# A change to a kernel

A Trainium2 kernel in raw Bass. Each change is traced through the code before it is run; then its result is given, and at the end why.

## The inputs

The reference program's inputs, by name, type and shape:

~~~text
x: float32 [6250, 128]
src: int32 [106250]
dst: int32 [106250]
edge_attr_128: float32 [106250, 128]
L0_gnn_phm_rule: float32 [4, 4, 4]
L0_gnn_W: float32 [4, 32, 32]
L0_gnn_bias: float32 [128]
L0_gnn_beta: float32 []
L1_gnn_W: float32 [128, 128]
L1_gnn_a: float32 [64]
~~~

## The kernel

This version passes the check below. Parts that the changes do not touch are left out, as marked.

~~~python
import concourse.bass as bass
from concourse import mybir
from contextlib import ExitStack
F32 = mybir.dt.float32
BF16 = mybir.dt.bfloat16
I32 = mybir.dt.int32
ALU = mybir.AluOpType
ACT = mybir.ActivationFunctionType
P = 128
def sweep(eng, count, unroll, stages, reach=2, until=None):
    def static_step(s):
        for lag, stage in stages:
            if 0 <= s - lag < count:
                stage(s - lag, (s - lag) % unroll, (s - lag) // unroll)
    turns = (count - 1) // unroll
    first = -(-(max(lag for lag, _ in stages) + reach) // unroll)
    for s in range(first * unroll):
        static_step(s)
    with eng.Fori(first, turns) as i:
        for u in range(unroll):
            for lag, stage in stages:
                stage(i * unroll + (u - lag), (u - lag) % unroll, i if u >= lag else i - 1)
    for s in range(turns * unroll, until or count + max(lag for lag, _ in stages)):
        static_step(s)
def straight(count, stages):
    for s in range(count + max(lag for lag, _ in stages)):
        for lag, stage in stages:
            if 0 <= s - lag < count:
                stage(s - lag)
def apart(eng):
    eng.nop(nofuse=True)
def later(item, n):
    return not isinstance(item, int) or item >= n
def gnn_kernel(nc, x_in, src_in, dst_in, ea_in, rule_in, w0_in, bias_in, beta_in, w1_in, a_in, out):
    N, D = x_in.shape
    E = src_in.shape[0]
    PH = rule_in.shape[0]
    DB = D // PH
    HD = a_in.shape[0] // 2
    H = D // HD
    GB = 4
    GE = GB * P
    RING = 8
    NG = -(-E // (GE * RING)) * RING
    NB = NG * GB
    CT = -(-NB // P)
    FULL = E // P
    NT = -(-N // P)
    LAST = N - (NT - 1) * P
    NBAT = -(-NT // GB)
    TW = D + 2 * H
    IN_BANK = 3
    BIG = 2.0 ** 126
    NOWHERE = -100000
    EPS = 1e-5
    WIN = GE
    HALF = RING // 2
    OFF = 512
    WXB = 4
    DVE_SLOTS = (1, 3)
    WGT = 4
    HRING = 4
    assert NT % GB == 1 and (NBAT - 1) % WXB == 0 and WGT == WXB and NG % RING == 0
    ctx = ExitStack()
    with ctx:
        def sb(name, shape, dt=F32):
            return ctx.enter_context(nc.sbuf_tensor(name, shape, dt))
        def sem(name):
            return ctx.enter_context(nc.semaphore(name))
        def sems(name, n):
            return [sem(f"{name}{i}") for i in range(n)]
        h_dram = nc.dram_tensor("h_dram", [N, D], F32, kind="Internal").ap()
        wx_dram = nc.dram_tensor("wx_dram", [N + WIN, TW], F32, kind="Internal").ap()
        flag_dram = nc.dram_tensor("flag_dram", [NB * P + P], BF16, kind="Internal").ap()
        blk_dram = nc.dram_tensor("blk_dram", [2, CT * P], I32, kind="Internal").ap()
        ident = sb("ident", [P, P])
        beta_ident = sb("beta_ident", [P, P])
        iota_i = sb("iota_i", [P, P], I32)
        iota_f = sb("iota_f", [P, P])
# ... lines 80 to 82 left out
        head_pick = sb("head_pick", [P, H])
        neg_ident = sb("neg_ident", [P, P])
        junk = sb("junk", [1, 1])
        zero_row = sb("zero_row", [1, WIN], BF16)
        beta = sb("beta", [P, 1])
        bias_all = sb("bias_all", [P, D])
# ... lines 89 to 119 left out
        FIN = 4
        pos = sb("pos", [P, 2, GE])
        elu_e = sb("elu_e", [P, 2, GE])
        fin = sb("fin", [P, 2, GE])
        def over(buffer):
            flat = buffer[:, :, :] if len(buffer.shape) == 3 else buffer[:, :, :, :].rearrange("p a b c -> p a (b c)")
            return flat.rearrange("p a b -> p (a b)")[:, 0:CT * P].rearrange("p (t e) -> p t e", e=P)
        acc = sb("acc", [P, 2, N + WIN])
        msg = sb("msg", [P, RING, GB, TW])
        meta_g = sb("meta_g", [P, RING, 2 * GB], I32)
        flags = sb("flags", [P, 2, HALF * GE + 1], BF16)
        window = sb("window", [P, RING, GB, H])
        seg_max = sb("seg_max", [P, 2, GE])
        diff = sb("diff", [P, 2, GE])
        drop = sb("drop", [P, RING])
        scale = sb("scale", [P, RING])
        carried = sb("carried", [P, 2])
        wgt = sb("wgt", [P, WGT, GB, D])
        prod = sb("prod", [P, 2, GB, D])
        onehot = sb("onehot", [P, RING, GB, P])
        onehotT = sb("onehotT", [P, 2, GE])
        log_rows = msg[:, :, :, :].rearrange("p r b t -> p (r b t)")
        res = onehot[:, 0:FIN, :, :].rearrange("p s b d -> p s (b d)")
        above = wgt[:, :, :, :].rearrange("p s b d -> p s (b d)")
        logit_v = sb("logit_v", [P, GB * H])
        logit = sb("logit", [P, WGT, GB * H])
        logit_d = sb("logit_d", [P, 2, GB * H])
        dst_i, prev_i, src_i = (over(b).bitcast(I32) for b in (pos, elu_e, fin))
        dst_f, src_f, start_f = (over(b) for b in (aggT, hT, seg_max))
        sums = ctx.enter_context(nc.psum_tensor("sums", [P, 2, 2, WIN], F32))
        row_psum = sums[:, 1, 0, :]
        wgt_psum = sums[:, 1, 1, :]
        head_wgt = sums[:, 1, 0, 0:GB * H]
        head_run = sums[0:H, 1, 1, :]
        banks = ctx.enter_context(nc.psum_tensor("banks", [P, 4, GE], F32))
        bank = [banks[:, i, :] for i in range(4)]
        own_sums, spare_sums = sums[:, 0, :, :], banks[:, 0:2, :]
        iota_psum = bank[3][:, 0:P]
        LDX = 5
        const_ready = sem("const_ready")
        self_pool = sem("self_pool")
        pads_in = sem("pads_in")
        edges_in = sem("edges_in")
        weights_in = sem("weights_in")
        x_loaded = sems("x_loaded", LDX)
        node_pad = sem("node_pad")
        setup_dve = sem("setup_dve")
        base_found = sem("base_found")
        key_rows = sem("key_rows")
        dst_rows = sem("dst_rows")
        src_rows = sem("src_rows")
        table_T = sem("table_T")
        table_out = sem("table_out")
        flags_made = sem("flags_made")
        blk_made = sem("blk_made")
        tables_stored = sem("tables_stored")
        blk_loaded = sem("blk_loaded")
        a_made = sem("a_made")
        aug_psum = sem("aug_psum")
        aug_ready = sem("aug_ready")
        phm_ready = sem("phm_ready")
        beta_ready = sem("beta_ready")
        measured = sem("measured")
        normed = sem("normed")
# ... lines 184 to 214 left out
        def layer_sems(k):
            return dict(
# ... lines 217 to 223 left out
                headed=sem(f"headed{k}"),
                added=sem(f"added{k}"),
                scanned=sem(f"scanned{k}"),
                dropped=sem(f"dropped{k}"),
                shifted=sem(f"shifted{k}"),
                unturned=sem(f"unturned{k}"),
                weighed=sem(f"weighed{k}"),
                onehots=sem(f"onehots{k}"),
                onehotsT=sem(f"onehotsT{k}"),
                spread=sem(f"spread{k}"),
# ... lines 234 to 241 left out
        L0, L1 = layer_sems(0), layer_sems(1)
        NE_DMA = 9
        W_DMA = 3 + 2 * PH + H
        self_res = sem("self_res")
        packed_ready = sem("packed_ready")
        def sweep_edges(eng, stages, until=None):
            sweep(eng, NG, RING, stages, reach=RING, until=until)
        def extent(b):
            return (1, LAST) if b == NBAT - 1 else (GB, P)
        def last(stage, back, **where):
            g = NG - 1 - back
            stage(g, g % RING, g // RING, **where)
        block = ctx.enter_context(nc.Block())
        def offsets(eng, g):
            word = eng.value_load(packed[0:1, bass.ds(g, 1)], min_val=0, max_val=(WIN - P) * (1 + OFF + OFF * OFF))
            parts = (word % OFF, word // OFF % OFF, word // (OFF * OFF))
            return [0] + [nc.s_assert_within(eng.snap(x), 0, WIN - P, skip_runtime_bounds_check_because=
                                             "9 bits each, made by a min with WIN - P") for x in parts]
        @block.sync
        def _(sp):
            def rows(flat, lo, n):
                return flat[lo:lo + n * P].rearrange("(c e) -> c e", e=P)
# ... lines 264 to 312 left out
            def store_h(b, u, use):
                sp.wait_ge(ln0_h[u], use + 1)
                if isinstance(b, int) and b == NBAT - 1:
                    sp.dma_start(h_dram[b * GE:N, :], wgt[0:LAST, u, 0, :]).then_inc(h_stored[u], 16)
                else:
                    sp.dma_start(h_dram[bass.ds(b * GE, GE), :].rearrange("(t p) d -> p t d", p=P),
                                 wgt[:, u, :, :]).then_inc(h_stored[u], 16)
            sweep(sp, NBAT, WXB, [(0, store_h)])
            def load_lists(g, s, use, k):
                half = slice(s, s + HALF)
                if later(g, RING):
                    sp.wait_ge(k["onehots"], g - (RING - HALF))
                    apart(sp)
                    if k is L0:
# ... lines 327 to 334 left out
            def load_flags(g, s, k, rows):
                if later(g, RING):
                    sp.wait_ge(k["dropped"], g - (RING - HALF))
                    apart(sp)
                run = flag_dram[bass.ds(g * GE, HALF * GE + 1)].rearrange("(a e) -> a e", a=1)
                sp.dma_start(flags[0:rows, s // HALF, :], run.to_broadcast([rows, HALF * GE + 1])
                             ).then_inc(k["flagged"][s // HALF], 16)
            def load0(g, s, use):
# ... lines 343 to 346 left out
                if isinstance(g, int) and (g + 1) * GE > E:
# ... lines 348 to 353 left out
                    if rest > 0:
                        sp.dma_start(msg[0:rest, s, whole, 0:D], ea_in[E - rest:E, :]).then_inc(L0["loaded"][s], 16)
                else:
                    sp.dma_start(msg[:, s, :, 0:D],
# ... lines 358 to 360 left out
            def flags0(g, s, use):
                if s % HALF == 0:
                    load_flags(g, s, L0, P)
            sp.wait_ge(pads_stored, 16)
            sweep_edges(sp, [(0, load0), (1, flags0)])
            sp.wait_ge(L0["onehots"], NG)
            for q in range(HRING):
                sp.wait_ge(L0["gathered"][q], 64 * (NG // HRING))
            load_lists(0, 0, 0, L1)
            def store_wx(b, u, use):
                sp.wait_ge(mid_wx, b + 1)
                if isinstance(b, int) and b == NBAT - 1:
                    sp.dma_start(wx_dram[b * GE:N, :], msg[0:LAST, u, 0, :]).then_inc(wx_stored[u], 16)
                else:
                    sp.dma_start(wx_dram[bass.ds(b * GE, GE), :].rearrange("(t p) d -> p t d", p=P),
                                 msg[:, u, :, :]).then_inc(wx_stored[u], 16)
            sweep(sp, NBAT, WXB, [(0, store_wx)])
            sp.wait_ge(packed_ready, 1)
            def load1(g, s, use):
                if s % HALF == 0 and later(g, 1):
                    load_lists(g, s, use, L1)
                if isinstance(g, int) and g == 0:
                    for u in range(WXB):
                        sp.wait_ge(wx_stored[u], 16 * ((NBAT - 1 - u) // WXB + 1))
                if later(g, RING):
                    sp.wait_ge(L1["targets"], g - (RING - 1))
                first = sp.value_load(blk_row[0:1, 1, bass.ds(g * GB, 1)], min_val=0, max_val=N - 1)
                offset = offsets(sp, g)
                for b in range(GB):
                    sp.dma_start(window[:, s, b, :], wx_dram[bass.ds(first + offset[b], P), D + H:TW]).then_inc(L1["windowed"][s], 16)
            def flags1(g, s, use):
                if s % HALF == 0:
                    load_flags(g, s, L1, H)
            sweep_edges(sp, [(0, load1), (2, flags1)])
            def store_out(b):
                t, r = extent(b)
                sp.wait_ge(fin_out, b + 1)
                if t == 1:
                    sp.dma_start(out[b * GE:N, :], res[0:r, b % FIN, 0:D]).then_inc(out_stored[b % FIN], 16)
                else:
                    sp.dma_start(out[b * GE:(b + 1) * GE, :].rearrange("(t p) d -> p t d", p=P),
                                 res[:, b % FIN, :].rearrange("p (t d) -> p t d", d=D)).then_inc(out_stored[b % FIN], 16)
# ... lines 403 to 405 left out
        def loads0(g):
            if (g + 1) * GE <= E:
                return 1
            left = max(E - g * GE, 0)
            return (left >= P) + (left % P > 0)
        @block.gpsimd
        def _(pool):
# ... lines 413 to 441 left out
            pool.memset(spare[:, :], 1.0).then_inc(self_pool, 1)
            pool.memset(zero_row[:, :], 0.0).then_inc(self_pool, 1)
            pool.memset(msg[:, :, :, :], 0.0).then_inc(self_pool, 1)
            pool.wait_ge(self_pool, 17)
            pool.memset(junk[:, :], 0.0).then_inc(const_ready, 1)
            def batch_numbers(b, u, done):
                n = 1 if isinstance(b, int) and b == NBAT - 1 else GB
                apart(pool)
                pool.tensor_copy(norm_b[:, u, :, 0:n], norm[:, :, bass.ds(b * GB, n)]).then_inc(done, 1)
            def numbers0(b, u, use):
                if later(b, WXB):
                    pool.wait_ge(ln0_h[u], use)
                batch_numbers(b, u, ln0_numbers)
            def residual(b, u, use):
                if u not in DVE_SLOTS:
                    pool.wait_ge(ln0_h[u], use + 1)
                    apart(pool)
                    last = isinstance(b, int) and b == NBAT - 1
                    t = GB if not last else 1
                    tiles = nodes[:, bass.ds(b * GB, t), :] if not last else nodes[:, b * GB:b * GB + 1, :]
                    pool.tensor_tensor(tiles, tiles, wgt[:, u, 0:t, :], ALU.add).then_inc(ln0_sum[u], 1)
            pool.wait_ge(normed, 1)
            sweep(pool, NBAT, WXB, [(0, numbers0), (2, residual)])
            for u in range(WXB):
                pool.wait_ge(h_stored[u], 16 * ((NBAT - 1 - u) // WXB + 1))
            def gather0(g, s, use):
                pool.wait_ge(L0["listed"][s // HALF], 16 * (use + 1))
                if later(g, HRING):
                    pool.wait_ge(L0["lifted"], g - (HRING - 1))
                apart(pool)
                for b in range(GB):
                    pool.indirect_dma_start(hg[:, s % HRING, b, :], None, h_dram,
                                            bass.IndirectOffsetOnAxis(ap=meta_g[:, s, b:b + 1], axis=0)
                                            ).then_inc(L0["gathered"][s % HRING], 16)
# ... lines 476 to 480 left out
            def add_bias(b):
                t = 1 if b == NBAT - 1 else GB
                tiles = nodes[:, b * GB:b * GB + t, :]
                pool.tensor_tensor(tiles, tiles, bias_all[:, :].rearrange("p (a d) -> p a d", a=1).to_broadcast([P, t, D]),
                                   ALU.add).then_inc(bias_added, 1)
            straight(NBAT, [(0, add_bias)])
            def near0(b):
                w = LAST if b == NBAT - 1 else GE
                seed = ring_h[:, b % HRING, 0:w]
                pool.wait_ge(mid_seed, b + 1)
                if b >= 2:
                    pool.wait_ge(mid_lifted, b - 1)
                pool.tensor_tensor(diff[:, b % 2, 0:w], acc[:, 1, b * GE:b * GE + w], seed, ALU.mult).then_inc(mid_near, 1)
                pool.wait_ge(mid_near, b + 1)
                pool.tensor_tensor(seed, acc[:, 0, b * GE:b * GE + w], seed, ALU.mult).then_inc(mid_quot, 1)
            straight(NBAT, [(0, near0)])
            def gather1(g, s, use):
                pool.wait_ge(L1["listed"][s // HALF], 16 * (use + 1))
                if later(g, RING):
                    pool.wait_ge(L1["multiplied"], g - (RING - 1))
                apart(pool)
                for b in range(GB):
                    pool.indirect_dma_start(msg[:, s, b, :], None, wx_dram,
                                            bass.IndirectOffsetOnAxis(ap=meta_g[:, s, b:b + 1], axis=0)
                                            ).then_inc(L1["gathered"][s], 16)
            for u in range(WXB):
                pool.wait_ge(wx_stored[u], 16 * ((NBAT - 1 - u) // WXB + 1))
            sweep_edges(pool, [(0, gather1)])
            def residual_sum(b):
                if b % 2:
                    pool.wait_ge(fin_above, b // 2 + 1)
                    tiles = above[:, b % FIN, :].rearrange("p (t d) -> p t d", d=D)
                    pool.tensor_tensor(tiles, tiles, nodes[:, b * GB:(b + 1) * GB, :], ALU.add).then_inc(fin_sum, 1)
            straight(NBAT, [(0, residual_sum)])
        @block.scalar
        def _(act):
            def h0(b, u, use):
                if u not in DVE_SLOTS:
                    act.wait_ge(ln0_numbers, b + 1)
                    if later(b, WXB):
                        act.wait_ge(h_stored[u], 16 * use)
                        act.wait_ge(ln0_sum[u], use)
                    apart(act)
                    for t in range(1 if isinstance(b, int) and b == NBAT - 1 else GB):
                        ins = act.activation(wgt[:, u, t, :], nodes[:, bass.ds(b * GB + t, 1), :].rearrange("p a d -> p (a d)"),
                                             ACT.Relu, bias=norm_b[:, u, 1, t:t + 1], scale=norm_b[:, u, 0, t:t + 1])
                    ins.then_inc(ln0_h[u], 1)
# ... lines 528 to 537 left out
            def logs(b):
                if b < RING:
                    return onehot[:, b, :, :].rearrange("p b n -> p (b n)")
                return log_rows[:, (b - RING) * GE:(b - RING + 1) * GE]
            def merge(g, s, use, k, read_out, where=own_sums):
                if not (isinstance(g, int) and g == 0):
                    node = act.value_load(blk_row[0:1, 1, bass.ds(g * GB, 1)], min_val=0, max_val=N - 1)
                act.wait_ge(k["summed"], g + 1)
                if isinstance(g, int) and g == 0:
                    if read_out is not None:
                        act.wait_ge(read_out, NBAT)
                    act.activation(acc[:, :, 0:WIN], where, ACT.Copy).then_inc(k["merged"], 1)
                    return
                act.wait_ge(k["factored"], g + 1)
                act.wait_ge(k["merged"], g)
                apart(act)
                act.activation(carried[:, :], acc[:, :, bass.ds(node, 1)].rearrange("p k a -> p (k a)"), ACT.Copy,
                               scale=scale[:, s:s + 1]).then_inc(k["acts"], 1)
                act.wait_ge(k["acts"], g)
                apart(act)
                act.activation(acc[:, 0, bass.ds(node, 1)], where[:, 0, 0:1], ACT.Identity,
                               bias=carried[:, 0:1])
                act.activation(acc[:, 1, bass.ds(node, 1)], where[:, 1, 0:1], ACT.Identity,
                               bias=carried[:, 1:2])
                act.activation(acc[:, :, bass.ds(node + 1, WIN - 1)], where[:, :, 1:WIN], ACT.Copy
                               ).then_inc(k["merged"], 1)
            act.wait_ge(weights_in, 16 * W_DMA)
            act.wait_ge(blk_loaded, 16)
            for u in range(WXB):
                if u not in DVE_SLOTS:
                    act.wait_ge(ln0_sum[u], (NBAT - 1 - u) // WXB + 1)
            def weigh0(g, s, use):
                act.wait_ge(L0["unturned"], g + 1)
                if later(g, WGT):
                    act.wait_ge(L0["summed"], g - (WGT - 1))
                act.activation(wgt[:, s % WGT, :, :], bank[2][:, :].rearrange("p (b d) -> p b d", b=GB), ACT.Exp)
                if later(g, 1):
                    act.wait_ge(L0["multiplied"], g)
                act.activation(wgt_psum, bank[2][:, :], ACT.Exp).then_inc(L0["weighed"], 1)
                act.wait_ge(L0["dropped"], g + 1)
                act.activation(scale[:, s:s + 1], drop[:, s:s + 1], ACT.Exp).then_inc(L0["factored"], 1)
            def merge0(g, s, use):
                merge(g, s, use, L0, None)
            def lift0(g, s, use):
                turn = 2 * use + (s >= HRING)
                act.wait_ge(L0["gathered"][s % HRING], 64 * (turn + 1))
                if later(g, 1):
                    act.wait_ge(L0["added"], g)
                act.activation(row_psum, ring_h[:, s % HRING, :], ACT.Copy).then_inc(L0["lifted"], 1)
            sweep_edges(act, [(5, merge0), (0, lift0), (3, weigh0)], until=NG + 4)
            act.activation(spare[:, :], spare[:, :], ACT.Ln)
            last(merge0, 0)
            act.wait_ge(L0["merged"], NG)
            def log0(b):
                w = LAST if b == NBAT - 1 else GE
                act.activation(logs(b)[:, 0:w], acc[:, 1, b * GE:b * GE + w], ACT.Ln).then_inc(mid_log, 1)
            def seed0(b):
                w = LAST if b == NBAT - 1 else GE
                act.wait_ge(mid_log, b + 1)
                if b >= HRING:
                    act.wait_ge(mid_out, b - HRING + 1)
                act.activation(ring_h[:, b % HRING, 0:w], logs(b)[:, 0:w], ACT.Exp, scale=-1.0).then_inc(mid_seed, 1)
            def lift_near0(b):
                w = LAST if b == NBAT - 1 else GE
                act.wait_ge(mid_near, b + 1)
                if b >= HRING:
                    act.wait_ge(mid_agg, b - HRING + 1)
                act.activation(bank[b % HRING][:, 0:w], diff[:, b % 2, 0:w], ACT.Copy).then_inc(mid_lifted, 1)
            for b in range(HRING):
                log0(b)
            for b in range(HRING):
                seed0(b)
            for b in range(HRING - 1):
                lift_near0(b)
            for b in range(HRING, NBAT):
                log0(b)
            lift_near0(HRING - 1)
# ... lines 615 to 620 left out
            def h1(b):
                if b >= 2:
                    act.wait_ge(mid_hT_psum, b - 1)
                for t in range(1 if b == NBAT - 1 else GB):
                    n = b * GB + t
                    ins = act.activation(hn[:, b % 2, t, :], nodes[:, n, :], ACT.Relu,
                                         bias=norm[:, 1, n:n + 1], scale=norm[:, 0, n:n + 1])
                ins.then_inc(mid_h, 1)
            straight(NBAT, [(0, h1)])
            def weigh1(g, s, use):
                act.wait_ge(L1["shifted"], g + 1)
                if later(g, 1):
                    act.wait_ge(L1["multiplied"], g)
                act.activation(head_wgt, logit_d[:, s % 2, :], ACT.Exp).then_inc(L1["headed"], 1)
                if later(g, WGT):
                    act.wait_ge(L1["summed"], g - (WGT - 1))
                act.activation(wgt[:, s % WGT, :, :].rearrange("p b (h d) -> p (b h) d", h=H),
                               logit_d[:, s % 2, :].rearrange("p (k a) -> p k a", a=1).to_broadcast([P, GB * H, HD]),
                               ACT.Exp).then_inc(L1["weighed"], 1)
                act.activation(scale[:, s:s + 1], bank[3][:, 64 + s:65 + s], ACT.Exp).then_inc(L1["factored"], 1)
            def spread1(g, s, use):
                act.wait_ge(L1["onehotsT"], g + 1)
                if later(g, 2):
                    act.wait_ge(L1["targets"], g - 1)
                act.activation(onehotT[:, s % 2, :], bank[0][:, :], ACT.Copy).then_inc(L1["spread"], 1)
            def merge1(g, s, use, where=own_sums):
                merge(g, s, use, L1, mid_agg, where)
            sweep_edges(act, [(5, weigh1), (1, spread1), (7, merge1)], until=NG + 2)
            last(weigh1, 2)
            last(merge1, 4)
            last(weigh1, 1)
            last(merge1, 3, where=spare_sums)
            last(merge1, 2)
            last(weigh1, 0)
            last(merge1, 1, where=spare_sums)
            last(merge1, 0)
            def elu(b):
                t, r = extent(b)
                y = ring_h[0:r, b % HRING, 0:t * D]
                below = bank[b % HRING][0:r, 0:t * D]
                act.wait_ge(fin_y, b + 1)
                if b % 2:
                    if b >= FIN:
                        act.wait_ge(fin_out, b - FIN + 1)
                    act.activation(above[0:r, b % FIN, 0:t * D], y, ACT.Relu).then_inc(fin_above, 1)
                act.activation(below, y, ACT.Relu, scale=-1.0).then_inc(fin_neg, 1)
                act.wait_ge(fin_neg, b + 1)
                act.activation(below, below, ACT.Exp, scale=-1.0).then_inc(fin_exp, 1)
            straight(NBAT, [(0, elu)])
        @block.vector
        def _(dve):
            dve.memset(nodes[:, NT - 1, :], 0.0).then_inc(node_pad, 1)
            links = [0]
            def link(ins):
                links[0] += 1
                ins.then_inc(setup_dve, 1)
                dve.wait_ge(setup_dve, links[0])
            def statistics(b):
                apart(dve)
                for t in range(1 if isinstance(b, int) and b == NBAT - 1 else GB):
                    ins = dve.bn_stats(stats[:, bass.ds(b * GB + t, 1), :].rearrange("p a k -> p (a k)"),
                                       nodes[:, bass.ds(b * GB + t, 1), :].rearrange("p a d -> p (a d)"))
                ins.then_inc(measured, 1)
# ... lines 684 to 715 left out
            link(dve.tensor_tensor(start_f[:, :, :], dst_i[:, :, :], prev_i[:, :, :], ALU.not_equal))
            dve.tensor_scalar(flag_b[:, :, :], start_f[:, :, :], -BIG, None, ALU.mult).then_inc(flags_made, 1)
            dve.tensor_tensor(dst_f[:, :, :], dst_f[:, :, :], blk_f[:, :, 2:3].to_broadcast([P, CT, P]), ALU.subtract
                              ).then_inc(key_rows, 1)
# ... lines 720 to 727 left out
            def h0(b, u, use):
                if u in DVE_SLOTS:
# ... lines 730 to 742 left out
                    lnx = diff[:, 0, :].rearrange("p (t d) -> p t d", d=D)
                    dve.tensor_scalar(wgt[:, u, :, :], lnx, 0.0, None, ALU.max).then_inc(ln0_h[u], 1)
                    tiles = nodes[:, bass.ds(b * GB, GB), :]
                    dve.scalar_tensor_tensor(tiles, lnx, 0.0, tiles, ALU.max, ALU.add).then_inc(ln0_part, 2)
            sweep(dve, NBAT, WXB, [(0, h0)])
            dve.wait_ge(blk_loaded, 16)
            off_b = blk_row[0:1, 0, :].rearrange("a (g b) -> a g b", b=GB)
            link(dve.tensor_scalar(packed[:, :], off_b[:, :, 3], 9, None, ALU.logical_shift_left))
            link(dve.tensor_tensor(packed[:, :], packed[:, :], off_b[:, :, 2], ALU.bitwise_or))
            link(dve.tensor_scalar(part[:, :], packed[:, :], 9, None, ALU.logical_shift_left))
            dve.tensor_tensor(packed[:, :], part[:, :], off_b[:, :, 1], ALU.bitwise_or).then_inc(packed_ready, 1)
            dve.wait_ge(weights_in, 16 * W_DMA)
# ... lines 755 to 760 left out
            dve.sem_inc(phm_ready, 1)
            dve.tensor_scalar(neg_ident[:, :], ident[:, :], -1.0, None, ALU.mult)
            dve.tensor_scalar(beta_ident[:, :], ident[:, :], beta[:, 0:1], None, ALU.mult).then_inc(beta_ready, 1)
            for j in range(2):
                ins = dve.tensor_scalar(a_heads[:, j * H:(j + 1) * H], head_mask[:, :], a_col[:, j:j + 1], None, ALU.mult)
            ins.then_inc(a_made, 1)
            dve.wait_ge(aug_psum, 1)
            dve.tensor_copy(w1_aug[:, 0:D], bank[0][:, 0:D])
            dve.tensor_copy(w1_aug[:, D:TW], bank[0][:, D:TW]).then_inc(aug_ready, 1)
            def one_hot(g, s, use, k):
                if later(g, RING):
                    dve.wait_ge(k["summed"], g - (RING - 1))
                dve.wait_ge(k["listed"][s // HALF], 16 * (use + 1))
                key = meta_g[:, s, GB:2 * GB].bitcast(F32)
                for b in range(GB):
                    ins = dve.tensor_scalar(onehot[:, s, b, :], iota_f[:, :], key[:, b:b + 1], None, ALU.is_equal)
                ins.then_inc(k["onehots"], 1)
            def segment_max(g, s, use, k, n, data):
                par = s % 2
                run = data if k is L0 else head_run
                run_end = seg_max[0:n, 1 - par, GE - 1:GE]
                lo = s % HALF * GE
                flag = flags[0:n, s // HALF, lo:lo + GE + 1]
# ... lines 784 to 792 left out
                if k is L0 and later(g, 2):
                    dve.wait_ge(L0["unturned"], g - 1)
                dve.tensor_tensor_scan(seg_max[0:n, par, ::-1], flag[:, GE:0:-1], run[:, ::-1], -BIG,
                                       ALU.add, ALU.max).then_inc(k["scanned"], 1)
                dve.wait_ge(k["scanned"], 2 * g + 2)
                if not (isinstance(g, int) and g == 0):
                    if later(g, RING):
                        dve.wait_ge(k["factored"], g - (RING - 1))
                    dve.scalar_tensor_tensor(drop[0:n, s:s + 1], run_end, seg_max[0:n, par, 0:1],
                                             flag[:, 0:1], ALU.subtract, ALU.add).then_inc(k["dropped"], 1)
                else:
                    dve.memset(drop[0:n, s:s + 1], 0.0).then_inc(k["dropped"], 1)
            def add0(g, s, use):
                base = sum(loads0(q) for q in range(s, min(g, NG) if isinstance(g, int) else 0, RING))
                want = 16 * (base + loads0(g)) if isinstance(g, int) else 16 * (use + 1)
                dve.wait_ge(L0["loaded"][s], want)
                apart(dve)
                dve.wait_ge(L0["lifted"], g + 1)
                dve.tensor_tensor(msg[:, s, :, 0:D], msg[:, s, :, 0:D],
                                  row_psum.rearrange("p (b d) -> p b d", b=GB), ALU.add
                                  ).then_inc(L0["added"], 1)
            def maxima0(g, s, use):
                dve.wait_ge(L0["msgT"], g + 1)
                segment_max(g, s, use, L0, P, bank[s % 2][:, :])
            def products0(g, s, use):
                if later(g, 2):
                    dve.wait_ge(L0["summed"], g - 1)
                dve.wait_ge(L0["weighed"], g + 1)
                dve.tensor_tensor(prod[:, s % 2, :, :], wgt_psum.rearrange("p (b d) -> p b d", b=GB), msg[:, s, :, 0:D],
                                  ALU.mult).then_inc(L0["multiplied"], 1)
            def one_hot0(g, s, use):
                if later(g, RING):
                    dve.wait_ge(L0["summed"], g - (RING - 1))
                dve.wait_ge(L0["listed"][s // HALF], 16 * (use + 1))
                key = meta_g[:, s, GB:2 * GB].bitcast(F32).rearrange("p (b a) -> p b a", a=1).to_broadcast([P, GB, P])
                steps = iota_psum.rearrange("p (a n) -> p a n", a=1).to_broadcast([P, GB, P])
                dve.tensor_tensor(onehot[:, s, :, :], steps, key, ALU.is_equal).then_inc(L0["onehots"], 1)
            dve.wait_ge(table_out, 2 * CT)
            link(dve.tensor_copy(iota_psum, iota_f[:, :]))
            sweep_edges(dve, [(0, add0), (0, one_hot0), (3, products0), (1, maxima0)])
            dve.tensor_scalar(phm_neg[:, :], phm[:, :, :].rearrange("p j b -> p (j b)"), -1.0, None, ALU.mult
                              ).then_inc(phm_turned, 1)
            def quotient0(b):
                w = LAST if b == NBAT - 1 else GE
                dve.wait_ge(mid_quot, b + 1)
                dve.wait_ge(mid_lifted, b + 1)
                rows = ring_h[:, b % HRING, 0:w]
                dve.scalar_tensor_tensor(rows, bank[b % HRING][:, 0:w], 2.0, rows, ALU.subtract, ALU.mult).then_inc(mid_agg, 1)
            def finish0(b):
                last = b == NBAT - 1
                t = 1 if last else GB
                rows = LAST if last else P
                dve.wait_ge(mid_out, b + 1)
                dve.wait_ge(bias_added, b + 1)
                tiles = nodes[0:rows, b * GB:b * GB + t, :]
                dve.tensor_tensor(tiles, tiles, sums[0:rows, b % 2, 0, 0:t * D].rearrange("p (t d) -> p t d", d=D), ALU.add
                                  ).then_inc(self_res, 1)
                dve.wait_ge(self_res, b + 1)
                statistics(b)
            straight(NBAT, [(0, quotient0), (2, finish0)])
            dve.wait_ge(measured, 2 * NBAT)
            norm_all_nodes()
            def hT1(b, u, use):
                dve.wait_ge(mid_hT_psum, b + 1)
                if later(b, 2):
                    dve.wait_ge(mid_wx_psum, b - 1)
                w = P if isinstance(b, int) and b == NBAT - 1 else GE
                dve.tensor_copy(hT[:, u % 2, 0:w], bank[u % 2][:, 0:w]).then_inc(mid_hT, 1)
            def wx1(b, u, use):
                dve.wait_ge(mid_wx_psum, b + 1)
                if later(b, WXB):
                    dve.wait_ge(wx_stored[u], 16 * use)
                if not (isinstance(b, int) and b == NBAT - 1):
                    dve.tensor_copy(msg[:, u, IN_BANK, :], sums[:, u % 2, 1, 0:TW])
                t = 1 if isinstance(b, int) and b == NBAT - 1 else IN_BANK
                dve.tensor_copy(msg[:, u, 0:t, :], bank[2 + u % 2][:, 0:t * TW].rearrange("p (t d) -> p t d", d=TW)
                                ).then_inc(mid_wx, 1)
            sweep(dve, NBAT, WXB, [(1, hT1), (3, wx1)])
            def one_hot1(g, s, use):
                one_hot(g, s, use, L1)
            def logits1(g, s, use):
                dve.wait_ge(L1["gathered"][s], 64 * (use + 1))
                dve.wait_ge(L1["targets"], g + 1)
                if later(g, 1):
                    dve.wait_ge(L1["logits"], 2 * g)
                dve.tensor_tensor(logit_v[:, :].rearrange("p (b h) -> p b h", h=H),
                                  bank[1][:, 0:GB * H].rearrange("p (b h) -> p b h", h=H),
                                  msg[:, s, :, D:D + H], ALU.add).then_inc(L1["logits"], 1)
                dve.wait_ge(L1["logits"], 2 * g + 1)
                dve.scalar_tensor_tensor(logit[:, s % WGT, :], logit_v[:, :], 0.2, logit_v[:, :], ALU.mult, ALU.max
                                         ).then_inc(L1["logits"], 1)
            def maxima1(g, s, use):
                dve.wait_ge(L1["msgT"], g + 1)
                segment_max(g, s, use, L1, H, bank[2][0:H, :])
            def shift1(g, s, use):
                dve.wait_ge(L1["unturned"], g + 1)
                if later(g, 2):
                    dve.wait_ge(L1["weighed"], g - 1)
                dve.tensor_tensor(logit_d[:, s % 2, :], logit[:, s % WGT, :], bank[3][:, 0:GB * H], ALU.subtract
                                  ).then_inc(L1["shifted"], 1)
            def products1(g, s, use):
                if later(g, 2):
                    dve.wait_ge(L1["summed"], g - 1)
                dve.wait_ge(L1["headed"], g + 1)
                head = head_wgt.rearrange("p (b h a) -> p b h a", h=H, a=1).to_broadcast([P, GB, H, HD])
                dve.tensor_tensor(prod[:, s % 2, :, :].rearrange("p b (h d) -> p b h d", h=H), head,
                                  msg[:, s, :, 0:D].rearrange("p b (h d) -> p b h d", h=H), ALU.mult
                                  ).then_inc(L1["multiplied"], 1)
            sweep_edges(dve, [(6, products1), (3, logits1), (5, shift1), (4, maxima1), (0, one_hot1)], until=NG + 2)
            last(products1, 3)
            last(shift1, 2)
# ... lines 904 to 911 left out
            def divide(b):
                t, r = extent(b)
                inv = inv_head[0:r, b % 2, 0:t * H]
                y = ring_h[0:r, b % HRING, 0:t * D]
                den = sums[0:r, b % 2, b // 2 % 2, 0:t * D].rearrange("p (k d) -> p k d", d=HD)[:, :, 0:1]
                dve.wait_ge(fin_psum, b + 1)
                dve.reciprocal(inv.rearrange("p (k a) -> p k a", a=1), den).then_inc(fin_inv, 1)
# ... lines 919 to 921 left out
                dve.wait_ge(fin_inv, b + 1)
                dve.tensor_tensor(y.rearrange("p (k d) -> p k d", d=HD),
                                  bank[b % HRING][0:r, 0:t * D].rearrange("p (k d) -> p k d", d=HD),
                                  inv.rearrange("p (k a) -> p k a", a=1).to_broadcast([r, t * H, HD]),
                                  ALU.mult).then_inc(fin_y, 1)
                if b % 2 == 0:
                    if b >= FIN:
                        dve.wait_ge(fin_out, b - FIN + 1)
                    dve.wait_ge(fin_y, b + 1)
                    dve.scalar_tensor_tensor(above[0:r, b % FIN, 0:t * D].rearrange("p (t d) -> p t d", d=D),
                                             y.rearrange("p (t d) -> p t d", d=D), 0.0,
                                             nodes[0:r, b * GB:b * GB + t, :], ALU.max, ALU.add).then_inc(fin_pos, 1)
            def finish1(b):
                t, r = extent(b)
                if b % 2:
                    dve.wait_ge(fin_sum, b // 2 + 1)
                else:
                    dve.wait_ge(fin_pos, b // 2 + 1)
                dve.wait_ge(fin_exp, b + 1)
                if b >= FIN:
                    dve.wait_ge(out_stored[b % FIN], 16 * (b // FIN))
                dve.scalar_tensor_tensor(res[0:r, b % FIN, 0:t * D], bank[b % HRING][0:r, 0:t * D], -1.0,
                                         above[0:r, b % FIN, 0:t * D], ALU.add, ALU.add).then_inc(fin_out, 1)
            straight(NBAT, [(0, divide), (2, finish1)])
        @block.tensor
        def _(pe):
            pe.wait_ge(const_ready, 1)
            pe.wait_ge(dst_rows, 1)
            pe.matmul(bank[0][:, 0:CT], group_pick[:, :], dst_f[:, :, 0], start=True, stop=True).then_inc(base_found, 1)
            pe.wait_ge(src_rows, 1)
            pe.wait_ge(key_rows, 1)
            for t in range(CT):
                if t:
                    pe.wait_ge(table_out, 2 * t - 1)
                pe.transpose(bank[2][:, 0:P], src_f[:, t, :], ident[:, :]).then_inc(table_T, 1)
                if t:
                    pe.wait_ge(table_out, 2 * t)
                pe.transpose(bank[3][:, 0:P], dst_f[:, t, :], ident[:, :]).then_inc(table_T, 1)
            pe.wait_ge(weights_in, 16 * W_DMA)
            pe.wait_ge(a_made, 1)
            pe.transpose(bank[0][:, 0:D], w1[:, :], ident[:, :])
            pe.matmul(bank[0][:, D:TW], w1[:, :], a_heads[:, :], start=True, stop=True).then_inc(aug_psum, 1)
            pe.wait_ge(aug_ready, 1)
            pe.wait_ge(packed_ready, 1)
            for par in range(1):
                for j in range(2):
                    ins = pe.matmul(sums[:, par, j, :], zero_row[0:1, 0:P], zero_row[0:1, :], start=True, stop=True)
            def segment_sums(g, s, k, where=own_sums, free=0):
                par = s % 2
                offset = offsets(pe, g)
                pe.wait_ge(k["onehots"], g + 1)
                pe.wait_ge(k["multiplied"], g + 1)
                if free:
                    pe.wait_ge(k["weighed"], g + 1)
                if later(g, 1):
                    pe.wait_ge(k["merged"], g - free)
                for b in range(GB):
                    off = offset[b]
                    for j, (what, slot) in enumerate(((prod, par), (wgt, s % WGT))):
                        ins = pe.matmul(where[:, j, bass.ds(off, P)], what[:, slot, b, :], onehot[:, s, b, :],
                                        start=(b == 0), stop=(b == GB - 1), skip_group_check=True)
                ins.then_inc(k["summed"], 1)
            def turn0(g, s, use):
                pe.wait_ge(L0["added"], g + 1)
                if later(g, 2):
                    pe.wait_ge(L0["scanned"], 2 * g - 2)
                for b in range(GB):
                    ins = pe.matmul(bank[s % 2][:, b * P:(b + 1) * P], msg[:, s, b, 0:D], beta_ident[:, :],
                                    start=True, stop=True)
                ins.then_inc(L0["msgT"], 1)
            def unturn0(g, s, use):
                if later(g, 1):
                    pe.wait_ge(L0["weighed"], g)
                pe.matmul(bank[2][:, :].rearrange("p (b d) -> p b d", b=GB), beta_ident[:, :], msg[:, s, :, 0:D],
                          start=True, stop=False, skip_group_check=True)
                pe.wait_ge(L0["scanned"], 2 * g + 2)
                for b in range(GB):
                    ins = pe.matmul(bank[2][:, b * P:(b + 1) * P], seg_max[:, s % 2, b * P:(b + 1) * P], neg_ident[:, :],
                                    start=False, stop=(b == GB - 1), skip_group_check=True)
                ins.then_inc(L0["unturned"], 1)
            def sums0(g, s, use):
                segment_sums(g, s, L0)
            pe.wait_ge(beta_ready, 1)
            sweep_edges(pe, [(4, sums0), (0, turn0), (2, unturn0)])
            pe.wait_ge(phm_ready, 1)
            pe.wait_ge(phm_turned, 1)
            def layer_out(b):
                last = b == NBAT - 1
                t, rows = (1, LAST) if last else (GB, P)
                if b >= 2:
                    pe.wait_ge(self_res, b - 1)
                pe.wait_ge(mid_agg, b + 1)
                for i in range(t):
                    ins = pe.matmul(sums[0:rows, b % 2, 0, i * D:(i + 1) * D],
                                    ring_h[:, b % HRING, i * P:i * P + rows], phm_neg[:, :], start=True, stop=True)
                ins.then_inc(mid_out, 1)
            straight(NBAT, [(0, layer_out)])
            def turn_h(b, u, use):
                pe.wait_ge(mid_h, b + 1)
                if later(b, 2):
                    pe.wait_ge(mid_hT, b - 1)
                for t in range(1 if isinstance(b, int) and b == NBAT - 1 else GB):
                    ins = pe.transpose(bank[u][:, t * P:(t + 1) * P], hn[:, u, t, :], ident[:, :])
                ins.then_inc(mid_hT_psum, 1)
            def layer_in(b, u, use):
                pe.wait_ge(mid_hT, b + 1)
                if later(b, 2):
                    pe.wait_ge(mid_wx, b - 1)
                elif isinstance(b, int) and b == 0:
                    pe.wait_ge(self_res, NBAT)
                for t in range(1 if isinstance(b, int) and b == NBAT - 1 else GB):
                    where = sums[:, u, 1, 0:TW] if t == IN_BANK else bank[2 + u][:, t * TW:(t + 1) * TW]
                    ins = pe.matmul(where, hT[:, u, t * P:(t + 1) * P], w1_aug[:, :], start=True, stop=True)
                ins.then_inc(mid_wx_psum, 1)
            sweep(pe, NBAT, 2, [(1, turn_h), (2, layer_in)])
            pe.wait_ge(mid_wx, NBAT)
            def onehotT1(g, s, use):
                pe.wait_ge(L1["onehots"], g + 1)
                if later(g, 1):
                    pe.wait_ge(L1["spread"], g)
                for b in range(GB):
                    ins = pe.transpose(bank[0][:, b * P:(b + 1) * P], onehot[:, s, b, :], ident[:, :])
                ins.then_inc(L1["onehotsT"], 1)
            def targets1(g, s, use):
                pe.wait_ge(L1["spread"], g + 1)
                pe.wait_ge(L1["windowed"][s], 16 * GB * (use + 1))
                if later(g, 1):
                    pe.wait_ge(L1["logits"], 2 * g - 1)
                for b in range(GB):
                    ins = pe.matmul(bank[1][:, b * H:(b + 1) * H], onehotT[:, s % 2, b * P:(b + 1) * P], window[:, s, b, :],
                                    start=True, stop=True)
                ins.then_inc(L1["targets"], 1)
            def turn1(g, s, use):
                pe.wait_ge(L1["logits"], 2 * g + 2)
                if later(g, 1):
                    pe.wait_ge(L1["scanned"], 2 * g - 1)
                for b in range(GB):
                    ins = pe.transpose(bank[2][0:H, b * P:(b + 1) * P], logit[:, s % WGT, b * H:(b + 1) * H], ident[:, :])
                ins.then_inc(L1["msgT"], 1)
            def unturn1(g, s, use):
                pe.wait_ge(L1["dropped"], g + 1)
                if later(g, 1):
                    pe.wait_ge(L1["shifted"], g)
                if later(g, 1):
                    pe.wait_ge(L1["factored"], g)
                pe.matmul(bank[3][:, 64 + s:65 + s], head_spread[:, :], drop[0:H, s:s + 1], start=True, stop=True)
                for b in range(GB):
                    ins = pe.transpose(bank[3][:, b * H:(b + 1) * H], seg_max[0:H, s % 2, b * P:(b + 1) * P], ident[0:H, 0:H])
                ins.then_inc(L1["unturned"], 1)
            def sums1(g, s, use, where=own_sums, free=0):
                segment_sums(g, s, L1, where, free)
            sweep_edges(pe, [(4, turn1), (1, onehotT1), (7, sums1), (2, targets1), (4, unturn1)], until=NG + 2)
            last(turn1, 1)
            last(sums1, 4)
            last(unturn1, 1)
            last(turn1, 0)
            pe.wait_ge(L1["spread"], NG)
            pe.wait_ge(L1["logits"], 2 * NG)
            last(sums1, 3, where=spare_sums, free=1)
            last(sums1, 2, free=1)
            last(unturn1, 0)
            last(sums1, 1, where=spare_sums, free=1)
            last(sums1, 0, free=1)
            def turn_out(b):
                t, r = extent(b)
                if b >= HRING:
                    pe.wait_ge(fin_out, b - HRING + 1)
                for i in range(t):
                    at = b * GE + i * P
                    pe.transpose(sums[0:r, b % 2, b // 2 % 2, i * D:(i + 1) * D], acc[:, 1, at:at + r], ident[:, :])
                    ins = pe.transpose(bank[b % HRING][0:r, i * D:(i + 1) * D], acc[:, 0, at:at + r], ident[:, :])
                ins.then_inc(fin_psum, 1)
            pe.wait_ge(L1["merged"], NG)
            straight(NBAT, [(0, turn_out)])
_INS = ["x", "src", "dst", "edge_attr_128", "L0_gnn_phm_rule", "L0_gnn_W", "L0_gnn_bias", "L0_gnn_beta",
        "L1_gnn_W", "L1_gnn_a"]
def kernel(**inputs):
# ... lines 1099 to 1103 left out
    for name in _INS:
# ... lines 1105 to 1108 left out
        args.append(nc.dram_tensor(f"in_{name}", a.shape, mybir.dt.from_np(a.dtype), kind="ExternalInput").ap())
    shape = _np.asarray(inputs["x"]).shape
    args.append(nc.dram_tensor("out_0", shape, F32, kind="ExternalOutput").ap())
# ... lines 1112 to 1115 left out
~~~

## The check

Each version is built for the chip and then run in the instruction-level simulator with its race detector on. The run must end, and the outputs must be finite and agree with the reference within bounds. A version can fail by a data race, a semaphore race, a deadlock, NaN or inf, wrong values, a read of memory that it has not written, or a refusal by the build. The simulator fills memory that was never written with NaN and refuses most reads of bytes that still belong to an earlier tile.

## Change 1, to the kernel above

~~~diff
--- before.py
+++ after.py
@@ -147,13 +147,15 @@
         dst_i, prev_i, src_i = (over(b).bitcast(I32) for b in (pos, elu_e, fin))
         dst_f, src_f, start_f = (over(b) for b in (aggT, hT, seg_max))
         sums = ctx.enter_context(nc.psum_tensor("sums", [P, 2, 2, WIN], F32))
-        row_psum = sums[:, 1, 0, :]
+        shift_psum = sums[:, 1, 0, :]
         wgt_psum = sums[:, 1, 1, :]
         head_wgt = sums[:, 1, 0, 0:GB * H]
         head_run = sums[0:H, 1, 1, :]
         banks = ctx.enter_context(nc.psum_tensor("banks", [P, 4, GE], F32))
         bank = [banks[:, i, :] for i in range(4)]
-        own_sums, spare_sums = sums[:, 0, :, :], banks[:, 0:2, :]
+        row_psum = bank[2]
+        own_sums = sums[:, 0, :, :]
+        spare_sums0, spare_sums = banks[:, 2:4, :], banks[:, 0:2, :]
         iota_psum = bank[3][:, 0:P]
         LDX = 5
         const_ready = sem("const_ready")
@@ -570,21 +572,31 @@
                 act.wait_ge(L0["unturned"], g + 1)
                 if later(g, WGT):
                     act.wait_ge(L0["summed"], g - (WGT - 1))
-                act.activation(wgt[:, s % WGT, :, :], bank[2][:, :].rearrange("p (b d) -> p b d", b=GB), ACT.Exp)
+                act.activation(wgt[:, s % WGT, :, :], shift_psum.rearrange("p (b d) -> p b d", b=GB), ACT.Exp)
                 if later(g, 1):
                     act.wait_ge(L0["multiplied"], g)
-                act.activation(wgt_psum, bank[2][:, :], ACT.Exp).then_inc(L0["weighed"], 1)
+                act.activation(wgt_psum, shift_psum, ACT.Exp).then_inc(L0["weighed"], 1)
                 act.wait_ge(L0["dropped"], g + 1)
                 act.activation(scale[:, s:s + 1], drop[:, s:s + 1], ACT.Exp).then_inc(L0["factored"], 1)
-            def merge0(g, s, use):
-                merge(g, s, use, L0, None)
+            def merge0(g, s, use, where=own_sums):
+                merge(g, s, use, L0, None, where)
             def lift0(g, s, use):
                 turn = 2 * use + (s >= HRING)
                 act.wait_ge(L0["gathered"][s % HRING], 64 * (turn + 1))
                 if later(g, 1):
                     act.wait_ge(L0["added"], g)
                 act.activation(row_psum, ring_h[:, s % HRING, :], ACT.Copy).then_inc(L0["lifted"], 1)
-            sweep_edges(act, [(5, merge0), (0, lift0), (3, weigh0)], until=NG + 4)
+            sweep_edges(act, [(5, merge0), (0, lift0), (3, weigh0)], until=NG - 1)
+            last(weigh0, 3)
+            last(merge0, 5)
+            last(weigh0, 2)
+            last(lift0, 0)
+            last(merge0, 4)
+            last(weigh0, 1)
+            last(merge0, 3, where=spare_sums0)
+            last(weigh0, 0)
+            last(merge0, 2)
+            last(merge0, 1, where=spare_sums0)
             act.activation(spare[:, :], spare[:, :], ACT.Ln)
             last(merge0, 0)
             act.wait_ge(L0["merged"], NG)
@@ -829,7 +841,15 @@
                 dve.tensor_tensor(onehot[:, s, :, :], steps, key, ALU.is_equal).then_inc(L0["onehots"], 1)
             dve.wait_ge(table_out, 2 * CT)
             link(dve.tensor_copy(iota_psum, iota_f[:, :]))
-            sweep_edges(dve, [(0, add0), (0, one_hot0), (3, products0), (1, maxima0)])
+            sweep_edges(dve, [(0, add0), (0, one_hot0), (3, products0), (1, maxima0)], until=NG - 1)
+            last(products0, 3)
+            last(maxima0, 1)
+            last(one_hot0, 0)
+            last(add0, 0)
+            last(products0, 2)
+            last(maxima0, 0)
+            last(products0, 1)
+            last(products0, 0)
             dve.tensor_scalar(phm_neg[:, :], phm[:, :, :].rearrange("p j b -> p (j b)"), -1.0, None, ALU.mult
                               ).then_inc(phm_turned, 1)
             def quotient0(b):
@@ -946,6 +966,7 @@
         @block.tensor
         def _(pe):
             pe.wait_ge(const_ready, 1)
+            pe.matmul(bank[3][:, :], zero_row[0:1, 0:P], zero_row[0:1, :], start=True, stop=True)
             pe.wait_ge(dst_rows, 1)
             pe.matmul(bank[0][:, 0:CT], group_pick[:, :], dst_f[:, :, 0], start=True, stop=True).then_inc(base_found, 1)
             pe.wait_ge(src_rows, 1)
@@ -992,17 +1013,28 @@
             def unturn0(g, s, use):
                 if later(g, 1):
                     pe.wait_ge(L0["weighed"], g)
-                pe.matmul(bank[2][:, :].rearrange("p (b d) -> p b d", b=GB), beta_ident[:, :], msg[:, s, :, 0:D],
+                pe.matmul(shift_psum.rearrange("p (b d) -> p b d", b=GB), beta_ident[:, :], msg[:, s, :, 0:D],
                           start=True, stop=False, skip_group_check=True)
                 pe.wait_ge(L0["scanned"], 2 * g + 2)
                 for b in range(GB):
-                    ins = pe.matmul(bank[2][:, b * P:(b + 1) * P], seg_max[:, s % 2, b * P:(b + 1) * P], neg_ident[:, :],
+                    ins = pe.matmul(shift_psum[:, b * P:(b + 1) * P], seg_max[:, s % 2, b * P:(b + 1) * P], neg_ident[:, :],
                                     start=False, stop=(b == GB - 1), skip_group_check=True)
                 ins.then_inc(L0["unturned"], 1)
-            def sums0(g, s, use):
-                segment_sums(g, s, L0)
+            def sums0(g, s, use, where=own_sums, free=0):
+                segment_sums(g, s, L0, where, free)
             pe.wait_ge(beta_ready, 1)
-            sweep_edges(pe, [(4, sums0), (0, turn0), (2, unturn0)])
+            sweep_edges(pe, [(4, sums0), (0, turn0), (2, unturn0)], until=NG - 1)
+            last(unturn0, 2)
+            last(sums0, 4)
+            last(turn0, 0)
+            last(unturn0, 1)
+            pe.wait_ge(L0["onehots"], NG)
+            pe.wait_ge(L0["added"], NG)
+            last(sums0, 3, where=spare_sums0, free=1)
+            last(sums0, 2, free=1)
+            last(unturn0, 0)
+            last(sums0, 1, where=spare_sums0, free=1)
+            last(sums0, 0, free=1)
             pe.wait_ge(phm_ready, 1)
             pe.wait_ge(phm_turned, 1)
             def layer_out(b):
~~~

### Trace

1. The diff, hunk by hunk.
   - Names: `shift_psum` takes sums[1,0], `row_psum` moves to bank[2], and `spare_sums0 = banks[:, 2:4, :]` is new.
   - ACT: `weigh0` reads `shift_psum`; `merge0` takes `where`; the sweep stops at NG-1 and ten `last` calls follow, around the `Ln`.
   - DVE: the sweep stops at NG-1, then eight `last` calls.
   - PE start: a zero matmul over bank[3].
   - PE layer 0: `unturn0` writes `shift_psum`; `sums0` takes `where` and `free`; the sweep stops at NG-1, then nine `last` calls with two waits among them.

2. Is every group issued once? Write n = NG, a multiple of 8. The static tail of `sweep` starts at n-8, and `until=NG - 1` ends it with s = n-2.
   - PE: sums to n-6, turn to n-2, unturn to n-4. Tail: unturn n-3, sums n-5, turn n-1, unturn n-2, sums n-4 (spare), sums n-3, unturn n-1, sums n-2 (spare), sums n-1.
   - ACT: merge to n-7, lift to n-2, weigh to n-5. Tail: weigh n-4, merge n-6, weigh n-3, lift n-1, merge n-5, weigh n-2, merge n-4 (spare), weigh n-1, merge n-3, merge n-2 (spare), then merge n-1 after the `Ln`.
   - DVE: add and one_hot to n-2, products to n-5, maxima to n-3. Tail: products n-4, maxima n-2, one_hot n-1, add n-1, products n-3, maxima n-1, products n-2, products n-1.
   
   Nothing is missing or doubled, and the spare groups n-4 and n-2 agree on both engines.

3. Do the tails wait in a circle? In order:
   - weigh n-4 needs unturned n-3 and multiplied n-4, both from the sweeps. merge n-6 needs summed n-5, which is present.
   - unturn n-3 needs weighed n-3 (weigh n-4) and scanned 2n-4 (maxima n-3). products n-4 needs summed n-5 and weighed n-3.
   - weigh n-3 needs unturned n-2 and multiplied n-3; both are now met. maxima n-2 needs msgT n-1 and unturned n-3.
   - lift n-1 needs added n-1 (present); add n-1 then sees lifted n.
   - sums n-5 needs merged n-5 (merge n-6). turn n-1 needs added n and scanned 2n-4. unturn n-2 needs weighed n-2 and scanned 2n-2.
   - products n-3 needs summed n-4 (sums n-5) and weighed n-2. weigh n-2 needs multiplied n-2, which that gives.
   - sums n-4 needs merged n-5. maxima n-1 needs msgT n and unturned n-2. sums n-3 needs merged n-4 (merge n-5).
   - unturn n-1 needs weighed n-1 and scanned 2n. products n-2 needs summed n-3 and weighed n-1. weigh n-1 needs unturned n, summed n-4 and multiplied n-1.
   - merge n-4, sums n-2 (merged n-3), merge n-3, products n-1 (summed n-2, weighed n), sums n-1 (merged n-2), merge n-2 and merge n-1 follow.
   
   Every wait points to something already reached, so there is no cycle.

4. Does `free=1` let PE overwrite sums that ACT still reads? The wait is `k["merged"], g - free`. sums n-3 in own waits for merged n-4, hence merge n-5, the last reader of own. sums n-2 in spare waits for merged n-3, hence merge n-4. sums n-1 waits for merged n-2, hence merge n-3. sums n-4 is the first use of spare. Merging one pair while PE fills the other touches different banks, as the Trainium skill's page on PSUM requires.

5. What else lives in banks 2 and 3 when spare is first written? Bank 2 holds `row_psum`, written by lift and read by add; `pe.wait_ge(L0["added"], NG)` covers both, since add waits for lifted. Bank 3 holds `iota_psum`, read only by `one_hot0`; `pe.wait_ge(L0["onehots"], NG)` covers it. Both stand before sums n-4.

6. Does the moved `row_psum` meet an earlier owner of bank 2? The table transposes wrote bank[2][:, 0:P] and were read out under `table_out`. `lift0` at g=0 waits for gathered[0] 64, whose indices come from the lists stored from those tables; ACT also waited for `blk_loaded`. The `load_lists` and store lines are partly left out, but a list load must follow the stored table. From g=1, `lift0` waits for added g, so the reader is finished. Add reads it after lifted g+1. One PSUM input with an SBUF input on VectorE is legal.

7. Is `shift_psum` safe? unturn g waits for weighed g, incremented by the second of the two activations that read the bank. weigh waits for unturned g+1. The first matmul has start=True over 512 columns, so no unwritten column is read; later ones accumulate on set bits. `wgt_psum` is sums[1,1], another bank. After the layer, `layer_out` for b=1 writes sums[1,0] after mid_agg 2, which lies behind ACT's `merged` NG and all weighs.

8. Can a spare bank deliver NaN through uncovered columns? Merge copies all 512 columns, while the four blocks cover only parts. Bank 2 was filled entirely by lift. Bank 3 had only 0:128 written, and the new matmul fills columns 0 to 511 with zeros. `zero_row` is memset before `pool.wait_ge(self_pool, 17)` and `const_ready`, on which PE waits first. Its [1,128] by [1,512] form is legal and fits one bank. Later transposes into bank 3 are PE work behind it, and DVE's iota copy waits for table_out 2*CT.

9. Do the stale finite values matter? Bits are cleared by start=True at b=0, offset 0, so later blocks overwrite or add correctly, including over data that ACT or DVE wrote. Columns beyond the group's nodes enter `acc`, but the next merge starts at or past this group's node and rewrites them. A carried first column of a new segment is multiplied by exp of about -BIG, which is 0, and the stale value is finite. The last merge reads own, zeroed at the start and since then finite.

10. Slots in the tail: wgt has four, and weigh n-1 waits for summed n-4, hence sums n-5. prod has two, and products n-1 waits for summed n-2, hence sums n-3. seg_max n-1 waits for unturned n-2. onehot is guarded by summed g-7. Turn n-1 reuses the bank read by maxima n-3, covered by scanned 2n-4.

11. Next users of banks 2 and 3: `lift_near0` writes them from ACT, after `act.wait_ge(L0["merged"], NG)`, so spare reads and PE writes are complete. No SBUF grows, and `last` is shadowed only inside functions that do not call it.

12. Weighed together, no fault stands. The riskiest new access is the spare sums over the iota and row banks; it is closed by the `onehots` and `added` waits at NG, with the bank 3 zero matmul making its untouched columns defined. The residual doubt is the partly hidden ordering between table readout and the first lift. A pass is expected.

Verdict before the run: it passes the check (chance of passing: 88 in 100).

### Result

The version passed the check. It also gave the right result on a Trainium2 chip.

## Why change 1 passed

A near version read memory that it had not written, or went out of bounds:

~~~text
RuntimeError: Attempt to read data for psum tensor banks (id: 2) accessed memory that's partially uninitialized
~~~

From that version to this one:

~~~diff
--- before.py
+++ after.py
@@ -967,4 +967,5 @@
         def _(pe):
             pe.wait_ge(const_ready, 1)
+            pe.matmul(bank[3][:, :], zero_row[0:1, 0:P], zero_row[0:1, :], start=True, stop=True)
             pe.wait_ge(dst_rows, 1)
             pe.matmul(bank[0][:, 0:CT], group_pick[:, :], dst_f[:, :, 0], start=True, stop=True).then_inc(base_found, 1)
~~~

The place most easily broken is the first spare-bank merge. `merge` copies both 512-column banks of `where`, with `where[:, j, 0:1]` for column 0 and `where[:, :, 1:WIN]` for the rest. `sums0` writes only four 128-column blocks per bank, at offsets that may overlap. `own_sums` is zeroed by the `for par in range(1)` matmuls, and `bank[2]` is filled by every `lift0`. The printed earlier writes to `bank[3]`, the table transposes and `iota_psum`, cover only columns 0:128. The added `pe.matmul(bank[3][:, :], zero_row[0:1, 0:P], zero_row[0:1, :], ...)` writes all 512, after `const_ready`, which follows the `zero_row` memset.

The near version differs by exactly that line, and its run stopped on tensor `banks`, "partially uninitialized". The message names no instruction; the reader is likely `last(merge0, 3, where=spare_sums0)`. The rule, that every PSUM byte read must have been written, comes from the message and the check.

Ordering holds too. `pe.wait_ge(L0["added"], NG)` and `pe.wait_ge(L0["onehots"], NG)` retire `row_psum` and `iota_psum` before `sums0` takes banks 2 and 3. `merged` at `g - free` keeps PE off the pair that ACT still reads: group NG-3 waits for NG-4 merges, the last of them group NG-5.

The trace in hindsight. Step 8 decided it: the merge reads whole banks, bank 3 had only 0:128 written, and the zero matmul fills the rest. Step 1 is false in "ten `last` calls follow, around the `Ln`": all ten added ACT calls precede the `Ln`; only the older `last(merge0, 0)` follows it. The tail counts of steps 2, 3, 4 and 10 hold on recount. Step 6 rested partly on left-out lines for the table readout; the pass settles that doubt for the simulator, and the chip run gave the right result. Step 9, on stale finite columns, depends on how the block starts are made, which is left out; the matching outputs settle it for this input only.

To carry over. When a windowed PSUM accumulation moves to another bank pair and its reader copies whole banks, check that every column of each new bank was written before the first copy, besides checking that the banks' former readers have finished.
